# A change to a kernel

A Trainium2 kernel in raw Bass. Each change is traced through the code before it is run; then its result is given, and at the end why.

## The inputs

The reference program's inputs, by name, type and shape:

~~~text
x: float32 [4, 256, 256]
fside_BxSxS_0: float32 [4, 256, 256]
cond_512: float32 [4, 64]
L0_cond_w: float32 [256]
L0_cond_u: float32 [256]
L0_ffn_weight1: bfloat16 [704, 256]
L0_ffn_weight2: bfloat16 [704, 256]
L0_ffn_weight3: bfloat16 [256, 704]
L1_cond_w: float32 [256]
L1_cond_u: float32 [256]
L1_ffn_router_w: float32 [256, 8]
L1_ffn_gate_w: float32 [8, 256, 256]
L1_ffn_up_w: float32 [8, 256, 256]
L1_ffn_down_w: float32 [8, 256, 256]
L1_ffn_shared_gate_w: float32 [256, 256]
L1_ffn_shared_up_w: float32 [256, 256]
L1_ffn_shared_down_w: float32 [256, 256]
L2_cond_w: float32 [256]
L2_cond_u: float32 [256]
L2_ffn_w_gate: float32 [1024, 256]
L2_ffn_w_up: float32 [1024, 256]
L2_ffn_w_down: float32 [256, 1024]
L2_ffn_ln_weight: float32 [1024]
L3_cond_w: float32 [256]
L3_cond_u: float32 [256]
L3_ffn_ln1_w: float32 [256]
L3_ffn_ln2_w: float32 [256]
L3_ffn_wq: float32 [256, 2048]
L3_ffn_wk: float32 [256, 2048]
L3_ffn_wv: float32 [256, 2048]
L3_ffn_wo: float32 [2048, 256]
L3_ffn_gate_w: float32 [16, 256]
L3_ffn_eg_w: float32 [16, 176, 256]
L3_ffn_eu_w: float32 [16, 176, 256]
L3_ffn_ed_w: float32 [16, 256, 176]
L3_ffn_sg_w: float32 [352, 256]
L3_ffn_su_w: float32 [352, 256]
L3_ffn_sd_w: float32 [256, 352]
~~~

## The kernel

This version passes the check below. Parts that the changes do not touch are left out, as marked.

~~~python
from contextlib import ExitStack
import concourse.bass as bass
from concourse import mybir
F32 = mybir.dt.float32
F32R = mybir.dt.float32r
BF16 = mybir.dt.bfloat16
ALU = mybir.AluOpType
ACT = mybir.ActivationFunctionType
AX = mybir.AxisListType
P = 128
BATCH, SEQ, D = 4, 256, 256
T = BATCH * SEQ
KD = D // P
W = 512
NCH = KD * T // W
LAYERS = 4
# ... lines 17 to 23 left out
BLOCK, SUPER = 64, 32
FF0 = 704
ROWS12 = 2 * FF0 // P
NB = FF0 * D // BLOCK
NSB = NB // SUPER
COLS12 = ROWS12 * D
COLS3 = KD * FF0
F0_TILES = [(f * P, min(P, FF0 - f * P)) for f in range((FF0 + P - 1) // P)]
class Kit:
    def __init__(self, nc):
        self.nc, self.numbers = nc, []
    def numbered(self, name):
        self.numbers.append(self.nc.alloc_semaphore(name=name))
        return self.numbers[-1]
    def clear(self):
        self.nc.clear_and_free_semaphores(self.numbers)
def halves(ap):
    return ap.rearrange("p h t -> p (h t)")
def make_kept(nc, k, sb):
    k.X = sb("X", [P, KD, T], F32)
    k.XC = sb("XC", [P, KD, T], F32)
    k.ONES = sb("ONES", [P, P], F32)
    k.IDB = sb("IDB", [P, P], BF16)
    k.IDF = sb("IDF", [P, P], F32)
def make_gain(nc, k, sb, sem):
    k.V = sb("V", [P, KD, T], F32)
    k.VG = k.V
    k.EK = sb("EK", [P, KD, T], F32)
    k.EKV = sb("EKV", [P, KD, T], F32)
    k.EUK = {layer: sb(f"EUK{layer}", [P, KD, T], F32) for layer in (2, 3)}
    k.GAIN = sb("GAIN", [P, 2, KD, T], F32)
    k.DEC = sb("DEC", [P, LAYERS * KD * BATCH], F32)
# ... lines 56 to 61 stand in the diff
    k.g_w = sem("g_w")
    k.g_scan = sem("g_scan")
    k.g_sum = sem("g_sum")
    k.g_add = sem("g_add")
    k.g_rec = sem("g_rec")
    k.g_done = sem("g_done")
def chunk(t, j):
    return halves(t)[:, bass.ds(j * W, W)]
def gain_layer(c):
    return c // NCH, c % NCH
def gain_summed(c):
    return c // NCH == 0
# ... lines 74 to 80 stand in the diff
    layer, j = gain_layer(c)
    if c >= 2:
# ... lines 83 to 88 stand in the diff
    if c >= 1:
        pe.wait_ge(k.g_done, c)
    pe.wait_ge(k.g_scan, 8 * c + 4)
    pe.wait_ge(k.expo, 4 + layer)
    pe.matmul(den[:], k.IDF[:], k.DF[slot][:], start=True, stop=False)
    pe.matmul(den[:], k.IDF[:], k.DB[slot][:], start=False, stop=False)
    pe.matmul(den[:], k.IDF[:], chunk(k.EUK[layer][:], j), start=False, stop=True).then_inc(k.g_sum, 1)
    pe.wait_ge(k.g_scan, 8 * c + 8)
    pe.wait_ge(k.g_w, c + 1)
    pe.matmul(num[:], k.IDF[:], k.NF[slot][:], start=True, stop=False)
    pe.matmul(num[:], k.IDF[:], k.NB[slot][:], start=False, stop=False)
    pe.matmul(num[:], k.IDF[:], k.WV[:, c % 2], start=False, stop=True).then_inc(k.g_sum, 1)
class GainVector:
    def __init__(self, v, k, c):
        self.v, self.k, self.c, self.slot = v, k, c, gain_slot(c)
        self.layer, self.j = gain_layer(c)
        self.at = 2 * c
    def piece(self, n):
        (self.den_scans, self.num_scans, self.add, self.divide)[n]()
    def both_ways(self, of, fw, bw):
        v, k = self.v, self.k
        for s in range(2):
            at = self.j * W + s * SEQ
            dec = k.DEC[:, self.at + s:self.at + s + 1]
            v.tensor_tensor_scan(fw[:, s * SEQ:(s + 1) * SEQ], dec.to_broadcast([P, SEQ]),
                                 halves(of[:])[:, at:at + SEQ], 0.0, ALU.mult, ALU.add).then_inc(k.g_scan, 1)
            v.tensor_tensor_scan(bw[:, s * SEQ:(s + 1) * SEQ - 1][:, ::-1], halves(of[:])[:, at + 1:at + SEQ][:, ::-1],
                                 dec.to_broadcast([P, SEQ - 1]), 0.0, ALU.add, ALU.mult).then_inc(k.g_scan, 1)
    def den_scans(self):
        v, k, c = self.v, self.k, self.c
        if gain_free(c):
            v.wait_ge(k.g_done, gain_free(c))
        self.both_ways(k.EK, k.DF[self.slot], k.DB[self.slot])
    def num_scans(self):
# ... lines 123 to 144 stand in the diff
        if gain_summed(c):
            v.wait_ge(k.g_sum, 2 * gain_sum_no(c) + 2)
        v.wait_ge(k.g_rec, c + 1)
        v.scalar_tensor_tensor(chunk(k.GAIN[:, self.layer % 2], self.j), k.DF[s][:], 1e8, num,
                               ALU.min, ALU.mult).then_inc(k.g_done, 1)
ORDER = [0, 2, 1, 3]
def cond_scalar(act, k, s, XH=None):
    for n, j in enumerate(ORDER):
        if s.res is not None:
            act.wait_ge(s.res, n + 1)
        if n >= 2:
            act.wait_ge(s.xc, n - 1)
        act.activation(s.SG[:, n % 2], chunk(k.X[:], j), ACT.Sigmoid).then_inc(s.sig, 1)
        if XH is not None and n >= 1:
            cond_high(act, k, s, XH, n - 1)
    if XH is not None:
        cond_high(act, k, s, XH, NCH - 1)
def cond_high(act, k, s, XH, n):
    act.wait_ge(s.xc, n + 1)
    act.activation(chunk(XH[:], ORDER[n]), chunk(k.XC[:], ORDER[n]), ACT.Copy).then_inc(s.xh, 1)
def cond_vector(v, k, s, par, acc=None, XH=None, XL=None):
    def residual(n):
        j = ORDER[n]
        v.tensor_tensor(chunk(k.X[:], j), chunk(k.X[:], j), acc[j][:], ALU.add).then_inc(s.res, 1)
    def low(n):
        v.wait_ge(s.xh, n + 1)
        v.tensor_tensor(chunk(XL[:], ORDER[n]), chunk(k.XC[:], ORDER[n]), chunk(XH[:], ORDER[n]).bitcast(F32),
                        ALU.subtract).then_inc(s.xl, 1)
    if acc is not None:
        residual(0)
        residual(1)
    for n, j in enumerate(ORDER):
        if acc is not None and n + 2 < NCH:
            residual(n + 2)
        v.wait_ge(s.sig, n + 1)
        v.tensor_tensor(chunk(k.XC[:], j), s.SG[:, n % 2], chunk(k.GAIN[:, par], j), ALU.mult).then_inc(s.xc, 1)
        if XL is not None and n >= 1:
            low(n - 1)
    if XL is not None:
        low(NCH - 1)
# ... lines 185 to 192 left out
def layer0(nc, k, io):
    b12, b3 = COLS12 // BLOCK, COLS3 // BLOCK
    NPAIR = 2 * len(F0_TILES)
# ... lines 196 to 198 left out
    with ExitStack() as ctx:
        def sb(name, shape, dt):
            return ctx.enter_context(nc.sbuf_tensor(name, shape, dt))
        def sem(name):
            return k.numbered(name)
        banks = k.banks
        half_banks = [b[:].bitcast(BF16) for b in banks]
        acc = [banks[4 + j] for j in range(NCH)]
        for layer in (0, 1):
            k.EUK[layer] = sb(f"EUK{layer}", [P, KD, T], F32)
        COND = sb("COND", [P, BATCH, 64], F32)
        WU = sb("WU", [P, LAYERS, 2, KD], F32)
# ... lines 211 to 213 left out
        ew = sb("ew", [P, LAYERS * KD], F32)
        base = sb("base", [P, LAYERS * KD], F32)
# ... lines 216 to 239 left out
        scal_d = nc.dram_tensor("block_max", (3 * NB,), BF16).ap()
        deq_d = nc.dram_tensor("block_scale", (3 * NB,), BF16).ap()
        cond = Cond("l0", sb, sem, residual=False)
        with nc.sbuf_tensor("STEP", [P, RING, COLS12], BF16) as STEP:
            pass
# ... lines 245 to 257 left out
        def _(sp):
# ... lines 259 to 262 left out
            sp.wait_ge(bmax, 2)
            sp.dma_start(scal_d[0:2 * NB].rearrange("(t p b) -> p t b", p=P, b=D // BLOCK),
                         blocks(bm[:, 0:b12], D // BLOCK)).then_inc(s_out, 16)
            sp.dma_start(scal_d[2 * NB:3 * NB].rearrange("(t p b) -> p t b", p=P, b=FF0 // BLOCK),
                         blocks(bm[:, b12:], FF0 // BLOCK)).then_inc(s_out, 16)
            sp.wait_ge(s_out, 32)
            sp.dma_start(q_s[:], scal_d.rearrange("(w p b) -> p w b", w=3, b=SUPER)).then_inc(s_in, 16)
            sp.wait_ge(qs, 12)
            sp.dma_start(deq_d.rearrange("(w p b) -> p w b", w=3, b=SUPER), q_d[:]).then_inc(d_out, 16)
            sp.wait_ge(d_out, 16)
            sp.dma_start(blocks(dq[:, 0:b12], D // BLOCK),
                         deq_d[0:2 * NB].rearrange("(t p b) -> p t b", p=P, b=D // BLOCK)).then_inc(d_in, 16)
            sp.dma_start(blocks(dq[:, b12:], FF0 // BLOCK),
                         deq_d[2 * NB:3 * NB].rearrange("(t p b) -> p t b", p=P, b=FF0 // BLOCK)).then_inc(d_in, 16)
        @block.gpsimd
        def _(pool):
            pool.memset(k.IDB[:], 0.0).then_inc(zeroed, 1)
            pool.memset(k.IDF[:], 0.0).then_inc(zeroed, 1)
            pool.wait_ge(zeroed, 2)
            for m in (k.IDB, k.IDF):
                pool.affine_select(out=m[:], in_=m[:], compare_op=ALU.not_equal, fill=1.0, base=0,
                                   pattern=[[-1, P]], channel_multiplier=1).then_inc(consts, 1)
            pool.memset(k.ONES[:], 1.0).then_inc(consts, 1)
            for t in (*k.NB, *k.DB):
                for s in range(2):
                    pool.memset(t[:, (s + 1) * SEQ - 1:(s + 1) * SEQ], 0.0).then_inc(consts, 1)
            pool.memset(WT12[:, :, ROWS12 * P:].bitcast(F32), 0.0).then_inc(consts, 1)
            pool.wait_ge(k.expo, 3)
            pool.wait_ge(k.g_vg, BATCH)
            for j in range(NCH):
                pool.tensor_tensor(chunk(k.EKV[:], j), chunk(k.EK[:], j), chunk(k.VG[:], j), ALU.mult).then_inc(k.g_ekv, 1)
            for c in range(2 * NCH):
                gain_pool(pool, k, c)
        @block.scalar
        def _(act):
            act.dma_start(COND[:].rearrange("p b c -> p (b c)"),
                          io["cond"].to_broadcast([P, BATCH * 64])).then_inc(ld_c, 16)
            act.dma_start(WU[:], io["wu"]).then_inc(ld_c, 16)
            act.wait_ge(factors, 1)
            act.activation(tf[:], tsum[:], ACT.Sigmoid).then_inc(small, 1)
            act.wait_ge(ld_c, 32)
            act.activation(ew[:].rearrange("p (l h) -> p l h", h=KD), WU[:, :, 0, :], ACT.Exp).then_inc(k.expo, 1)
            act.wait_ge(k.expo, 1)
            act.activation(base[:], ew[:], ACT.Exp, scale=-1.0).then_inc(k.expo, 1)
            act.wait_ge(capped, 1)
            act.activation(halves(k.EK[:]), halves(k.EK[:]), ACT.Exp).then_inc(k.expo, 1)
            act.wait_ge(factors, 3 + BATCH)
            act.wait_ge(capped, 1 + KD * LAYERS)
            for b in range(BATCH):
                t = slice(b * SEQ, (b + 1) * SEQ)
                act.activation(k.VG[:, :, t], k.V[:, :, t], ACT.Copy, scale=k.GF[:, b:b + 1]).then_inc(k.g_vg, 1)
            for l in range(LAYERS):
                act.wait_ge(capped, 1 + KD * (l + 1))
                act.activation(halves(k.EUK[l][:]), halves(k.EUK[l][:]), ACT.Exp).then_inc(k.expo, 1)
            for n, (b, at, cnt, h, t) in enumerate([(2, 0, 8, 0, 0), (3, 0, 3, 0, 8), (3, 3, 5, 1, 0), (4, 0, 6, 1, 5)]):
                act.wait_ge(turned, b - 1)
                act.activation(WT12[:, h, t * P:(t + cnt) * P], half_banks[b][:, at * P:(at + cnt) * P],
                               ACT.Copy).then_inc(wt, 1)
            act.wait_ge(turned, 4)
            act.activation(WT3[:, 0:4, :].rearrange("p f d -> p (f d)"), half_banks[5][:, 0:4 * D], ACT.Copy).then_inc(wt, 1)
            act.wait_ge(turned, 5)
            act.activation(WT3[:, 4, :], half_banks[7][:, 0:D], ACT.Copy).then_inc(wt, 1)
            act.activation(WT3[0:64, 5, :], half_banks[7][0:64, D:2 * D], ACT.Copy).then_inc(wt, 1)
            act.wait_ge(ld_x, 16)
            cond_scalar(act, k, cond, XH)
            def high(q):
# ... lines 329 to 333 left out
            for q in range(NPAIR):
# ... lines 335 to 341 left out
            high(NPAIR - 1)
        @block.vector
        def _(v):
            v.wait_ge(ld_c, 32)
            v.tensor_reduce(tsum[:], COND[:], AX.X, ALU.add).then_inc(factors, 1)
# ... lines 347 to 358 left out
            def caps(layers):
                for l in layers:
                    for h in range(KD):
                        v.tensor_scalar(k.EUK[l][:, h], k.V[:, h], WU[:, l, 1, h:h + 1], 30.0,
                                        ALU.add, ALU.min).then_inc(capped, 1)
            caps(range(LAYERS))
            v.wait_ge(small, 1)
            v.wait_ge(k.expo, 2)
            v.tensor_scalar(dfac[:], tf[:], 0.5, 0.5, ALU.mult, ALU.add).then_inc(factors, 1)
# ... lines 368 to 371 left out
            v.tensor_scalar(k.GF[:], tf[:], 0.2, 0.8, ALU.mult, ALU.add).then_inc(factors, 1)
            def scans(c):
                g = GainVector(v, k, c)
                g.den_scans()
                g.num_scans()
            def divide(c):
                GainVector(v, k, c).divide(banks[6][:], banks[7][:])
# ... lines 379 to 387 left out
            v.wait_ge(k.expo, 3)
# ... lines 389 to 391 left out
            divide(0)
            v.wait_ge(s_in, 16)
            v.tensor_reduce(q_sum[:], q_s[:], AX.X, ALU.add).then_inc(qs, 1)
            v.wait_ge(qmean, 1)
            v.tensor_scalar(q_mean[:], banks[6][:, 0:3], 1.0 / NB, None, ALU.mult).then_inc(qs, 1)
# ... lines 397 to 410 left out
            v.tensor_scalar(q_r[:], q_y[:], ROUND, ROUND, ALU.add, ALU.subtract).then_inc(qs, 1)
# ... lines 412 to 416 left out
            v.tensor_tensor(q_d[:], q_z[:], each(q_mean[0:NSB]), ALU.add).then_inc(qs, 1)
            scans(1)
            steps(0, COLS12, 0, 8, 11)
            divide(1)
            scans(2)
            steps(0, COLS12, 0, 11, NSTEP)
            divide(2)
            scans(3)
            v.tensor_tensor(blocks(SC[:, COLS12:], BLOCK), blocks(W3, BLOCK),
                            spread(rbm[:, b12:], BLOCK), ALU.mult).then_inc(scaled, 1)
            v.wait_ge(scaled, 3)
            def dequant(at, cols, where):
                for i, c in enumerate(range(0, cols, W)):
                    w = min(W, cols - c)
                    v.scalar_tensor_tensor(blocks(WQ[:, at + c:at + c + w], BLOCK),
                                           blocks(where[i][:, 0:w], BLOCK), NF4_VALUES[0],
                                           spread(dq[:, (at + c) // BLOCK:(at + c + w) // BLOCK], BLOCK),
                                           ALU.add, ALU.mult).then_inc(quant, 1)
            v.wait_ge(summed, NSTEP)
            v.wait_ge(d_in, 32)
            dequant(0, COLS12, banks[0:nb12])
            steps(COLS12, COLS3, NSTEP, 0, 5)
            divide(3)
            steps(COLS12, COLS3, NSTEP, 5, NSTEP)
            v.wait_ge(summed, 2 * NSTEP)
            dequant(COLS12, COLS3, [banks[5], banks[0], banks[1]])
            v.wait_ge(k.g_done, NCH)
            cond_vector(v, k, cond, 0, None, XH, XL)
            def low(q):
                size = F0_TILES[q // 2][1]
                v.wait_ge(hhi, q + 1)
                v.tensor_tensor(HL[0:size, q % 4], H[0:size, q % 2], HH[0:size, q % 4].bitcast(F32),
                                ALU.subtract).then_inc(hlo, 1)
            def gain_piece(n):
                GainVector(v, k, NCH + n // 4).piece(n % 4)
            for q in range(NPAIR):
                size = F0_TILES[q // 2][1]
                v.wait_ge(silu0, q + 1)
                if q >= 2:
                    v.wait_ge(hlo, q - 1)
                v.tensor_tensor(H[0:size, q % 2], S[0:size, q % 2], banks[2 * (q % 2) + 1][0:size],
                                ALU.mult).then_inc(hmul, 1)
                if q >= 1:
                    low(q - 1)
                if q < 4 * NCH - NPAIR:
                    gain_piece(2 * q)
                    gain_piece(2 * q + 1)
                else:
                    gain_piece(q + 4 * NCH - NPAIR)
            low(NPAIR - 1)
        @block.tensor
        def _(pe):
            pe.wait_ge(consts, 12)
            def sum_steps(n, cols, where, i):
                pe.wait_ge(step, n + 1)
                for b, c in enumerate(range(0, cols, W)):
                    w = min(W, cols - c)
                    mm = pe.matmul(where[b][:, 0:w], k.IDB[:], STEP[:, n % RING, c:c + w],
                                   start=(i == 0), stop=(i == NSTEP - 1))
                mm.then_inc(summed, 1)
            for i in range(NSTEP):
                sum_steps(i, COLS12, banks, i)
                if i == 4:
                    gain_tensor(pe, k, 0, banks[6], banks[7])
                if i == 7:
                    pe.wait_ge(qs, 1)
                    pe.wait_ge(k.g_done, 1)
                    pe.matmul(banks[6][:, 0:3], k.ONES[0:NSB], q_sum[:], start=True, stop=True).then_inc(qmean, 1)
                    pe.wait_ge(qs, 2)
                    gain_tensor(pe, k, 1, banks[6], banks[7])
                if i == 10:
                    gain_tensor(pe, k, 2, banks[6], banks[7])
            gain_tensor(pe, k, 3, banks[6], banks[7])
            pe.wait_ge(quant, nb12)
            for i in range(NSTEP):
                sum_steps(NSTEP + i, COLS3, [banks[5], banks[0], banks[1]], i)
            for idx in range(KD * ROWS12):
                h, t = idx // ROWS12, idx % ROWS12
                mm = pe.transpose(half_banks[2 + idx // 8][:, (idx % 8) * P:(idx % 8 + 1) * P],
                                  WQ[:, t * D + h * P:t * D + (h + 1) * P], k.IDB[:])
                if idx % 8 == 7 or idx == KD * ROWS12 - 1:
                    mm.then_inc(turned, 1)
            pe.wait_ge(quant, nb12 + nb3)
            pe.wait_ge(k.g_done, NCH)
# ... lines 501 to 510 left out
                if q == 0:
                    pe.wait_ge(wt, 7)
                pe.wait_ge(cond.xl, 2 * (n + 1))
                if q >= 2:
                    pe.wait_ge(hmul, q - 1)
                for o in range(2):
                    for i, (h, part) in enumerate([(0, XH), (0, XL), (1, XH), (1, XL)]):
                        mm = pe.matmul(banks[2 * (q % 2) + o][:], WT12[:, h, o * FF0 + f0:o * FF0 + f0 + P],
                                       part[:, h, n * W:(n + 1) * W], start=(i == 0), stop=(i == 3))
                mm.then_inc(gate_up, 1)
            def down(q):
                f, n = q // 2, q % 2
                size = F0_TILES[f][1]
                pe.wait_ge(hhi, q + 1)
                pe.wait_ge(hlo, q + 1)
                for m in range(KD):
                    for part in (HH, HL):
                        mm = pe.matmul(acc[2 * m + n][:], WT3[0:size, f, m * P:(m + 1) * P], part[0:size, q % 4],
                                       start=(f == 0 and part is HH), stop=(f == len(F0_TILES) - 1 and part is HL))
                mm.then_inc(down0, 1)
            for q in range(NPAIR + 2):
                if q < NPAIR:
                    up(q)
                if q >= 2:
                    down(q - 2)
LAG = 2
E1 = 8
F1 = 256
WCOLS1 = 3 * KD * F1
UP1, DOWN1 = KD * F1, 2 * KD * F1
TILES1 = (T + E1 * (P - 1)) // P
RING1 = 3
FIRST_GAIN1 = 2 * NCH
def gain_pieces():
    for c in range(FIRST_GAIN1, LAYERS * NCH):
        for what in ("den", "num", "add", "divide"):
            yield c, what
PIECES1 = list(gain_pieces())
STEPS1 = 4
def pieces_after(j):
    left = len(PIECES1) - STEPS1
    return PIECES1[STEPS1 + left * j // TILES1:STEPS1 + left * (j + 1) // TILES1]
def layer1(nc, k, io):
    NT = T // P
    with ExitStack() as ctx:
        def sb(name, shape, dt):
            return ctx.enter_context(nc.sbuf_tensor(name, shape, dt))
        def sem(name):
            return k.numbered(name)
        banks = k.banks
        acc = [banks[4 + j] for j in range(NCH)]
        WS = sb("WS1", [P, WCOLS1], F32)
        WE = sb("WE1", [P, E1 * WCOLS1], F32)
        RW = sb("RW1", [P, KD, E1], F32)
        PRIO = sb("PRIO1", [P, E1], F32)
        TILE = sb("TILE1", [P, TILES1, E1], F32)
        BEFORE = sb("BEFORE1", [P, P], BF16)
        ALL = sb("ALL1", [P, P], BF16)
        ONE8 = sb("ONE81", [P, E1], F32)
        ZERO = sb("ZERO1", [P, D], F32)
        top = sb("top1", [P, NT], F32)
        EQ = sb("EQ1", [P, NT, E1], F32)
        KEY = sb("KEY1", [P, NT, E1], F32)
        kmax = sb("kmax1", [P, NT], F32)
        HOT = sb("HOT1", [P, NT, E1], BF16)
        score = sb("score1", [P, NT], F32)
        need = sb("need1", [P, E1], F32)
        tiles = sb("tiles1", [P, E1], F32)
        ends = sb("ends1", [P, E1], F32)
        begin = sb("begin1", [P, E1], F32)
        AT = sb("AT1", [P, NT, E1], F32)
# ... lines 582 to 624 left out
            def load(j):
                if j >= RING1:
                    sp.wait_ge(xt_turned, j - RING1 + 1)
                sp.dma_start(XIN[:, j % RING1], xs_d[j * P:(j + 1) * P]).then_inc(x_in[j % RING1], 16)
            sp.wait_ge(scat, 16 * NT)
            for j in range(RING1):
                load(j)
            for j in range(TILES1):
                if j + RING1 < TILES1:
                    load(j + RING1)
                sp.wait_ge(y, j + 1)
                sp.dma_start(ys_d[j * P:(j + 1) * P], YO[:, j % RING1]).then_inc(y_out[j % RING1], 16)
        @block.gpsimd
        def _(pool):
            pool.memset(ZERO[:], 0.0).then_inc(made, 1)
            for e in range(E1):
                pool.memset(PRIO[:, e:e + 1], float(E1 - e)).then_inc(consts, 1)
            pool.memset(ONE8[:], 1.0).then_inc(consts, 1)
            pool.memset(ALL[:], 1.0).then_inc(consts, 1)
            pool.memset(BEFORE[:], 1.0).then_inc(made, 1)
            pool.wait_ge(made, 2)
            pool.affine_select(out=BEFORE[:], in_=BEFORE[:], compare_op=ALU.is_ge, fill=0.0, base=-1,
                               pattern=[[1, P]], channel_multiplier=-1).then_inc(consts, 1)
            for j in range(TILES1):
                pool.memset(TILE[:, j], float(j)).then_inc(consts, 1)
            for c in range(FIRST_GAIN1, FIRST_GAIN1 + 2):
                gain_pool(pool, k, c)
            pool.wait_ge(zeroed, 16)
            pool.wait_ge(pos, 10)
            for t in range(NT):
# ... lines 655 to 662 stand in the diff
                pool.indirect_dma_start(YG[:, t], None, ys_d, bass.IndirectOffsetOnAxis(ap=SLOT[:, t:t + 1], axis=0)
                                        ).then_inc(y_in[t], 16)
        @block.scalar
        def _(act):
            cond_scalar(act, k, cond)
            act.wait_ge(rt, 1)
            act.activation(score[:], top[:], ACT.Sigmoid).then_inc(sc, 1)
            act.wait_ge(sc, 1)
            act.wait_ge(turned, 1)
            for t in range(NT):
                act.activation(XTOK[:, t], banks[t // 2][:, (t % 2) * D:(t % 2 + 1) * D], ACT.Copy,
                               scale=score[:, t:t + 1]).then_inc(xtok, 1)
            for q in range(4):
                act.wait_ge(s_up, q + 1)
                if q >= 2:
                    act.wait_ge(s_h, q - 1)
                act.activation(SS[:, q % 2], shared_banks[q % 2][0][:], ACT.Silu).then_inc(s_silu, 1)
            def turn(j):
                act.wait_ge(xt_turned, j + 1)
                if j >= 2:
                    act.wait_ge(up, j - 1)
                act.activation(XT[:, j % 2], banks[2][:, 0:KD * P], ACT.Copy).then_inc(xt, 1)
            def product(j):
                act.wait_ge(h_turned, j + 1)
                if j >= 2:
                    act.wait_ge(down, j - 1)
                act.activation(HF[:, j % 2], banks[3][:, 0:F1], ACT.Copy).then_inc(hf, 1)
            def result(j):
                act.wait_ge(down, j + 1)
                if j >= RING1:
# ... lines 693 to 710 left out
        def _(v):
            cond_vector(v, k, cond, 1, acc)
            v.wait_ge(logits, 1)
            v.tensor_reduce(top[:], lg, AX.X, ALU.max).then_inc(rt, 1)
            v.wait_ge(rt, 1)
            v.tensor_tensor(EQ[:], lg, each(top[:]), ALU.is_equal).then_inc(rt, 1)
            v.wait_ge(rt, 2)
            v.wait_ge(consts, E1 + 3 + TILES1)
            v.tensor_tensor(KEY[:], EQ[:], over_tokens(PRIO[:]), ALU.mult).then_inc(rt, 1)
            v.wait_ge(rt, 3)
            v.tensor_reduce(kmax[:], KEY[:], AX.X, ALU.max).then_inc(rt, 1)
            v.wait_ge(rt, 4)
            v.tensor_tensor(HOT[:], KEY[:], each(kmax[:]), ALU.is_equal).then_inc(rt, 1)
            v.wait_ge(hot_sum, 1)
            v.tensor_scalar(need[:], total, 63.5, 1.0 / P, ALU.add, ALU.mult).then_inc(pos, 1)
            v.wait_ge(pos, 1)
            v.tensor_scalar(tiles[:], need[:], ROUND, ROUND, ALU.add, ALU.subtract).then_inc(pos, 1)
            v.wait_ge(pos, 2)
            v.tensor_tensor_scan(ends[:], ONE8[:], tiles[:], 0.0, ALU.mult, ALU.add).then_inc(pos, 1)
            v.wait_ge(pos, 3)
            v.tensor_tensor(begin[:], ends[:], tiles[:], ALU.subtract).then_inc(pos, 1)
            v.tensor_tensor(PAST[:], ends[:].rearrange("p (o e) -> p o e", o=1).to_broadcast([P, TILES1, E1]), TILE[:],
                            ALU.is_le).then_inc(pos, 1)
            v.wait_ge(pos, 4)
            v.scalar_tensor_tensor(AT[:], over_tokens(begin[:]), float(P), rank, ALU.mult, ALU.add).then_inc(pos, 1)
            v.wait_ge(pos, 5)
            v.tensor_reduce(which[:], PAST[:], AX.X, ALU.add).then_inc(pos, 1)
            v.wait_ge(pos, 6)
            v.tensor_tensor(AT[:], AT[:], HOT[:], ALU.mult).then_inc(pos, 1)
            v.wait_ge(pos, 8)
            v.tensor_reduce(place[:], AT[:], AX.X, ALU.add).then_inc(pos, 1)
            v.wait_ge(pos, 9)
            v.tensor_copy(SLOT[:], place[:]).then_inc(pos, 1)
            v.tensor_scalar(EID[:], which[:], float(E1 - 1), float(WCOLS1), ALU.min, ALU.mult).then_inc(pos, 1)
            def piece(c, what):
                g = GainVector(v, k, c)
                if what == "den":
                    g.den_scans()
                elif what == "num":
                    g.num_scans()
                elif what == "add":
                    g.add()
                else:
                    g.divide()
            for q in range(STEPS1):
                v.wait_ge(s_silu, q + 1)
                v.tensor_tensor(HS[:, q], SS[:, q % 2], shared_banks[q % 2][1][:], ALU.mult).then_inc(s_h, 1)
                piece(*PIECES1[q])
            for j in range(TILES1):
                v.wait_ge(silu, j + 1)
                if j >= 2:
                    v.wait_ge(h_turned, j - 1)
                v.tensor_tensor(HT[:, j % 2], ST[:, j % 2], banks[j % 2][:, F1:2 * F1], ALU.mult).then_inc(h, 1)
                for c, what in pieces_after(j):
                    piece(c, what)
        @block.tensor
        def _(pe):
            pe.wait_ge(cond.xc, NCH)
            pe.wait_ge(r_in, 16)
            for t in range(NT):
                for i in range(KD):
                    mm = pe.matmul(lg[:, t], k.XC[:, i, t * P:(t + 1) * P], RW[:, i], start=(i == 0), stop=(i == KD - 1))
            mm.then_inc(logits, 1)
            for t in range(NT):
                for i in range(KD):
                    mm = pe.transpose(banks[t // 2][:, (t % 2) * D + i * P:(t % 2) * D + (i + 1) * P],
                                      k.XC[:, i, t * P:(t + 1) * P], k.IDF[:])
            mm.then_inc(turned, 1)
            def shared_up(q):
                f, n = q // 2, q % 2
                for o in range(2):
                    for i in range(KD):
                        at = o * UP1 + i * F1 + f * P
                        mm = pe.matmul(shared_banks[q % 2][o][:], WS[:, at:at + P], k.XC[:, i, n * W:(n + 1) * W],
                                       start=(i == 0), stop=(i == KD - 1))
                mm.then_inc(s_up, 1)
            pe.wait_ge(ws_in, 16)
            shared_up(0)
            pe.wait_ge(rt, 5)
            pe.wait_ge(consts, E1 + 3)
            pe.matmul(rank[:], BEFORE[:], HOT[:], start=True, stop=False, skip_group_check=True)
            for t in range(NT - 1):
                after = HOT[:, t:t + 1].to_broadcast([P, NT - 1 - t, E1])
                pe.matmul(rank[:, t + 1:], ALL[:], after, start=False, stop=(t == NT - 2), skip_group_check=True)
            for t in range(NT):
                mm = pe.matmul(total, ALL[:], HOT[:, t], start=(t == 0), stop=(t == NT - 1), skip_group_check=True)
            mm.then_inc(hot_sum, 1)
# ... lines 798 to 855 left out
            for m in range(KD):
                for n in range(2):
                    if m == 0:
                        pe.wait_ge(y, TILES1 - (TILES1 - 1 - n) % 2)
                    else:
                        pe.wait_ge(k.g_done, LAYERS * NCH)
# ... lines 862 to 873 left out
def layer2(nc, k, io):
    NT = T // P
    with ExitStack() as ctx:
        def sb(name, shape, dt):
            return ctx.enter_context(nc.sbuf_tensor(name, shape, dt))
        def sem(name):
            return k.numbered(name)
# ... lines 881 to 924 left out
        def _(pool):
            pool.wait_ge(wsc, 2)
            pool.tensor_scalar(RAW[:, 2], RAW[:, 2], SW[:, 2:3], ROUND, ALU.mult, ALU.add).then_inc(dround, 1)
# ... lines 928 to 982 left out
        def _(v):
            cond_vector(v, k, cond, 0, [banks[4 + j] for j in range(NCH)])
# ... lines 985 to 995 left out
            for t in range(NT):
                v.tensor_scalar(Q32[:, t], banks[t // 2][:, (t % 2) * D:(t % 2 + 1) * D], SX[:, t:t + 1], ROUND,
                                ALU.mult, ALU.add).then_inc(q32, 1)
# ... lines 999 to 1007 left out
            for m in range(2):
                v.tensor_scalar(RAW[:, m], RAW[:, m], SW[:, m:m + 1], ROUND, ALU.mult, ALU.add).then_inc(wsc, 1)
# ... lines 1010 to 1025 left out
            v.tensor_scalar(ms[:], ss[:], 1.0 / FF2, 1e-6, ALU.mult, ALU.add).then_inc(post, 1)
# ... lines 1027 to 1044 left out
            for t in range(NT):
                v.tensor_scalar(H[:, t], H[:, t], s2[:, t:t + 1], ROUND, ALU.mult, ALU.add).then_inc(hr, 1)
# ... lines 1047 to 1053 left out
        def _(pe):
            pe.wait_ge(cond.xc, NCH)
# ... lines 1056 to 1111 left out
GROUPS = HEADS // 2
GCOL = 512
EPS3 = 1e-6
class Norm:
# ... lines 1116 to 1126 left out
    def scalar(self, act, k):
        act.wait_ge(self.mean, 1)
        act.activation(self.rt[:], self.ms[:], ACT.Sqrt).then_inc(self.root, 1)
        for n in range(NCH):
            act.wait_ge(self.xn, n + 1)
            j = ORDER[n]
            act.activation(chunk(self.XH[:], j), chunk(self.HN[:], j), ACT.Copy).then_inc(self.xh, 1)
    def vector(self, v, k, LN):
        v.wait_ge(self.sums, 1)
        v.tensor_scalar(self.ms[:], k.banks[0][:, 0:T // P], 1.0 / D, EPS3, ALU.mult, ALU.add).then_inc(self.mean, 1)
        v.wait_ge(self.root, 1)
        v.reciprocal(self.rstd[:], self.rt[:]).then_inc(self.rec, 1)
        for n in range(NCH):
            j = ORDER[n]
            v.wait_ge(self.spread, n // 2 + 1)
            v.scalar_tensor_tensor(chunk(self.HN[:], j), chunk(k.XC[:], j), LN[:, self.col, j // 2:j // 2 + 1],
# ... lines 1143 to 1145 left out
        self.low(v, NCH - 1)
    def low(self, v, n):
        v.wait_ge(self.xh, n + 1)
        j = ORDER[n]
        v.tensor_tensor(chunk(self.XL[:], j), chunk(self.HN[:], j), chunk(self.XH[:], j).bitcast(F32),
# ... lines 1151 to 1172 left out
def steps_of(g):
    last = isinstance(g, int) and g == GROUPS - 1
    for step in PLAN:
        kind, n = step[0], int(step[1:])
        if kind == "D":
            if not last:
                yield "C", n, g + 1
        else:
            yield kind, n, g
def layer3_cond(nc, k):
    with ExitStack() as ctx:
# ... lines 1184 to 1191 left out
        def _(v):
            cond_vector(v, k, cond, 1, [k.banks[4 + j] for j in range(NCH)])
def layer3_attention(nc, k, io):
    scale = float(HD) ** -0.5
    with ExitStack() as ctx:
        def sb(name, shape, dt):
            return ctx.enter_context(nc.sbuf_tensor(name, shape, dt))
        def sem(name):
            return ctx.enter_context(nc.semaphore(name))
# ... lines 1201 to 1232 left out
        def evacuate(eng, g, c, do):
            eng.wait_ge(proj, 12 * g + c + 1)
            if later(g):
                if c < 4:
                    eng.wait_ge(scores, 8 * (g - 1) + 4)
                elif c < 8:
# ... lines 1239 to 1251 left out
        def split_low(pool, g, slot):
            for m in range(4):
                pool.wait_ge(w_high, 4 * g + (m + 1))
                c = slice(m * GCOL, (m + 1) * GCOL)
                pool.tensor_tensor(WL[:, slot, c], RAW[:, slot, c], WH[:, slot, c].bitcast(F32),
# ... lines 1257 to 1268 left out
        def split_high(act, g, count, slot, m):
            act.wait_ge(raw_in[slot], 16 * count)
# ... lines 1271 to 1273 left out
            act.activation(WH[:, slot, c], RAW[:, slot, c], ACT.Copy).then_inc(w_high, 1)
# ... lines 1275 to 1313 left out
        def _(v):
# ... lines 1315 to 1320 left out
            def body(g, u, r):
                for kind, n, to in steps_of(g):
# ... lines 1323 to 1327 left out
                    if kind == "S":
# ... lines 1329 to 1331 left out
                        for i, (a, b) in enumerate(((0, P), (P, 3 * P))):
                            v.tensor_tensor_reduce(EX[:, s, a:b], banks[2 + s][:, a:b], MASK[:, 2 * P - (b - a):],
                                                   1.0, NEG, ALU.add, ALU.max,
# ... lines 1335 to 1351 left out
                    if kind == "W":
                        v.wait_ge(wo, 4 * g + n + 1)
                        v.tensor_tensor(chunk(k.XC[:], n), chunk(k.XC[:], n), banks[n % 2][:], ALU.add).then_inc(added, 1)
# ... lines 1355 to 1358 left out
        def _(pe):
            norm.tensor(pe, k)
            def project(g, slot, n):
                s = n % 2
                if n == 0:
                    pe.wait_ge(w_low, 4 * (g + 1))
                    if not later(g):
                        pe.wait_ge(norm.xl, NCH)
                if n in (4, 5) and later(g):
                    pe.wait_ge(added, 4 * g - 5 + n)
                elif n >= 2 or later(g):
                    pe.wait_ge(evac[s], 6 * g + n // 2)
                if 4 <= n < 8:
                    for t in (2 * (n - 4), 2 * (n - 4) + 1):
                        passes = [(h, x, w) for h in range(KD) for x, w in ((XH, WH), (XL, WH), (XH, WL))]
                        for i, (h, x, w) in enumerate(passes):
                            at = 2 * GCOL + h * 2 * HD
                            mm = pe.matmul(banks[s][:, (t % 2) * 2 * HD:(t % 2 + 1) * 2 * HD],
                                           x[:, h, t * P:(t + 1) * P], w[:, slot, at:at + 2 * HD],
                                           start=(i == 0), stop=(i == len(passes) - 1))
                else:
# ... lines 1380 to 1382 left out
                    for i, (h, x, w) in enumerate(passes):
                        at = (c2 // 2) * GCOL + (h * 2 + head) * HD
                        mm = pe.matmul(banks[s][:], w[:, slot, at:at + HD], x[:, h, half * W:(half + 1) * W],
                                       start=(i == 0), stop=(i == len(passes) - 1))
                mm.then_inc(proj, 1)
            def output(slot, n, heads):
                m, half = n // 2, n % 2
                for head in heads:
                    for i, (w, x) in enumerate(((WH, AH), (WH, AL), (WL, AH))):
                        at = 3 * GCOL + head * D + m * P
                        mm = pe.matmul(banks[n % 2][:], w[:, slot, at:at + P], x[:, head, half * W:(half + 1) * W],
                                       start=(head == 0 and i == 0), stop=(head == 1 and i == 2))
                return mm
            def body(g, u, r):
                slot = 0 if u is None else (1 + u) % 2
                last = isinstance(g, int) and g == GROUPS - 1
                for kind, n, to in steps_of(g):
# ... lines 1400 to 1402 left out
                    if kind == "C":
                        project(to, slot if n >= 4 else 1 - slot, n)
# ... lines 1405 to 1432 left out
                    if kind == "P":
                        pe.wait_ge(al, 8 * g + 4)
                        pe.wait_ge(evac[s], 6 * g + (6 if last else 8))
                        output(slot, n, (0,))
                    if kind == "W":
# ... lines 1438 to 1441 left out
                        output(slot, n, (1,) if n < 2 else (0, 1)).then_inc(wo, 1)
# ... lines 1443 to 1455 left out
def pieces(c):
    at, end = c * P, min((c + 1) * P, TAILS3)
    while at < end:
        which, lo = divmod(at, TAIL3)
        n = min(TAIL3 - lo, end - at)
        yield at - c * P, n, which // 2, which % 2, lo
# ... lines 1462 to 1468 left out
class Packed:
    TWS = 3
    def __init__(self, nc, k, sb, sem, weights, routed_d, XH, XL):
# ... lines 1472 to 1488 left out
        for i in range(UNITS3):
            n = 2 if i < PAIRS3 else 2 * sum(len(list(pieces(2 * (i - PAIRS3) + f))) for f in range(len(chunks_of(i))))
            raw[i % 2] += 16 * n
            self.raw_count[i] = raw[i % 2]
        for w in range(1, SETS3):
            tw[w % self.TWS] += 16 * (2 if w < PAIRS3 else len(list(pieces(w - PAIRS3))))
            self.tw_count[w] = tw[w % self.TWS]
    def load_raw(self, sp, i):
        slot = i % 2
        if i >= 2:
            sp.wait_ge(self.w_low, 3 * (i - 1))
        up = self.RAW[:, slot, 0:2 * GC3].rearrange("p (o r) -> p o r", r=2 * P)
        if i < PAIRS3:
            sp.dma_start(up, self.weights[i][:, 0:4 * 3 * P].rearrange("p (o r) -> p o r", r=3 * P)[:, :, 0:2 * P]
                         ).then_inc(self.raw_in[slot], 16)
            sp.dma_start(self.RAW[:, slot, 2 * GC3:], self.weights[i][:, 12 * P:12 * P + 2 * D]).then_inc(
                self.raw_in[slot], 16)
            return
        for f in range(len(chunks_of(i))):
            for at, n, pair, which, lo in pieces(2 * (i - PAIRS3) + f):
                r = 2 * P + which * HEAD3 + lo
                sp.dma_start(up[:, :, f * P + at:f * P + at + n],
                             self.weights[pair][:, 0:4 * 3 * P].rearrange("p (o r) -> p o r", r=3 * P)[:, :, r:r + n]
                             ).then_inc(self.raw_in[slot], 16)
                r = which * HEAD3 + lo
                sp.dma_start(self.RAW[at:at + n, slot, 2 * GC3 + f * D:2 * GC3 + (f + 1) * D],
                             self.weights[pair][r:r + n, 12 * P + 2 * D:]).then_inc(self.raw_in[slot], 16)
    def load_tw(self, sp, w):
        slot = w % self.TWS
# ... lines 1518 to 1521 left out
        else:
            parts = [(at, n, pair, which) for at, n, pair, which, lo in pieces(w - PAIRS3)]
        for at, n, pair, which in parts:
            row = 2 * (pair - 1) + which if pair else EXPERTS3
            sp.dma_start(self.TW[at:at + n, slot], self.routed_d[row:row + 1].to_broadcast([n, T])).then_inc(
                self.tw_in[slot], 16)
# ... lines 1528 to 1637 left out
def layer3_experts(nc, k, io):
    NT = T // P
    with ExitStack() as ctx:
        def sb(name, shape, dt):
            return ctx.enter_context(nc.sbuf_tensor(name, shape, dt))
        def sem(name):
            return ctx.enter_context(nc.semaphore(name))
# ... lines 1645 to 1697 left out
        def _(v):
# ... lines 1699 to 1706 left out
            v.tensor_reduce(tot[:], PR[:], AX.X, ALU.add).then_inc(rt, 1)
# ... lines 1708 to 1722 left out
            v.tensor_reduce(tot[:], CW[:], AX.X, ALU.add).then_inc(rt, 1)
# ... lines 1724 to 1729 left out
        def _(pe):
            norm.tensor(pe, k)
            pe.wait_ge(norm.xl, NCH)
# ... lines 1733 to 1749 left out
def store(nc, k, io):
    with ExitStack() as ctx:
# ... lines 1752 to 1756 left out
        def _(v):
            for n, j in enumerate(ORDER):
                v.tensor_tensor(chunk(k.XC[:], j), chunk(k.XC[:], j), k.banks[4 + j][:], ALU.add).then_inc(owned, 1)
                v.wait_ge(owned, n + 1)
                v.tensor_tensor(chunk(k.X[:], j), chunk(k.X[:], j), chunk(k.XC[:], j), ALU.add).then_inc(added, 1)
        @block.sync
        def _(sp):
            for n, j in enumerate(ORDER):
                sp.wait_ge(added, n + 1)
                sp.dma_start(io["out"][:, j * W:(j + 1) * W], chunk(k.X[:], j)).then_inc(sent, 16)
            sp.wait_ge(sent, 16 * NCH)
# ... lines 1768 to 1782 left out
def kernel(**inputs):
# ... lines 1784 to 1796 left out
    host = {
# ... lines 1798 to 1800 left out
        "wu": np.stack([np.stack([vector(a[f"L{l}_cond_{n}"]) for n in "wu"], 1) for l in range(LAYERS)], 1),
# ... lines 1802 to 1804 left out
    host["l1_experts"] = np.stack([
        np.concatenate([flat(rows(g)), flat(rows(u)), flat(rows(d))], 1)
        for g, u, d in [(a["L1_ffn_shared_gate_w"], a["L1_ffn_shared_up_w"], a["L1_ffn_shared_down_w"])]
        + list(zip(a["L1_ffn_gate_w"], a["L1_ffn_up_w"], a["L1_ffn_down_w"]))])
# ... lines 1809 to 1842 left out
~~~

## The check

Each version is built for the chip and then run in the instruction-level simulator with its race detector on. The run must end, and the outputs must be finite and agree with the reference within bounds. A version can fail by a data race, a semaphore race, a deadlock, NaN or inf, wrong values, a read of memory that it has not written, or a refusal by the build. The simulator fills memory that was never written with NaN and refuses most reads of bytes that still belong to an earlier tile.

## Change 1, to the kernel above

~~~diff
--- before.py
+++ after.py
@@ -56,6 +56,8 @@
     k.GF = sb("GF", [P, BATCH], F32)
     k.WV = sb("WV", [P, 2, W], F32)
     k.NF, k.NB, k.DF, k.DB = [[sb(f"{n}{i}", [P, W], F32) for i in range(2)] for n in ("NF", "NB", "DF", "DB")]
+    k.g_both = sem("g_both")
+    k.g_all = sem("g_all")
     k.expo = sem("expo")
     k.g_vg = sem("g_vg")
     k.g_ekv = sem("g_ekv")
@@ -74,7 +76,7 @@
 def gain_sum_no(c):
     return sum(gain_summed(i) for i in range(c))
 def gain_slot(c):
-    return c % 2 if gain_summed(c) else 0
+    return c % 2
 def gain_free(c):
     return max([i + 1 for i in range(c) if gain_slot(i) == gain_slot(c)], default=0)
 def gain_pool(pool, k, c):
@@ -83,6 +85,17 @@
         pool.wait_ge(k.g_done, c - 1)
     pool.wait_ge(k.expo, 4 + layer)
     pool.tensor_tensor(k.WV[:, c % 2], chunk(k.EUK[layer][:], j), chunk(k.VG[:], j), ALU.mult).then_inc(k.g_w, 1)
+def gain_queue(pool, k, c):
+    layer, j = gain_layer(c)
+    slot = gain_slot(c)
+    n = c - gain_sum_no(c)
+    pool.wait_ge(k.g_scan, 8 * c + 8)
+    pool.dma_start(k.DF[slot][:], k.DB[slot][:], accum_op=ALU.add).then_inc(k.g_both, 16)
+    pool.dma_start(k.NF[slot][:], k.NB[slot][:], accum_op=ALU.add).then_inc(k.g_both, 16)
+    pool.wait_ge(k.g_both, 32 * n + 32)
+    pool.wait_ge(k.g_w, c + 1)
+    pool.dma_start(k.DF[slot][:], chunk(k.EUK[layer][:], j), accum_op=ALU.add).then_inc(k.g_all, 16)
+    pool.dma_start(k.NF[slot][:], k.WV[:, c % 2], accum_op=ALU.add).then_inc(k.g_all, 16)
 def gain_tensor(pe, k, c, den, num):
     layer, j = gain_layer(c)
     slot = gain_slot(c)
@@ -123,22 +136,12 @@
         self.v.wait_ge(self.k.g_ekv, self.j + 1)
         self.both_ways(self.k.EKV, self.k.NF[self.slot], self.k.NB[self.slot])
     def add(self):
-        v, k, c, s = self.v, self.k, self.c, self.slot
-        n = 4 * (c - gain_sum_no(c))
-        v.wait_ge(k.g_scan, 8 * c + 8)
-        v.tensor_tensor(k.DF[s][:], k.DF[s][:], k.DB[s][:], ALU.add).then_inc(k.g_add, 1)
-        v.tensor_tensor(k.NF[s][:], k.NF[s][:], k.NB[s][:], ALU.add).then_inc(k.g_add, 1)
-        v.wait_ge(k.expo, 4 + self.layer)
-        v.wait_ge(k.g_add, n + 1)
-        v.tensor_tensor(k.DF[s][:], k.DF[s][:], chunk(k.EUK[self.layer][:], self.j), ALU.add).then_inc(k.g_add, 1)
-        v.wait_ge(k.g_w, c + 1)
-        v.wait_ge(k.g_add, n + 2)
-        v.tensor_tensor(k.NF[s][:], k.NF[s][:], k.WV[:, c % 2], ALU.add).then_inc(k.g_add, 1)
+        pass
     def divide(self, den=None, num=None):
         v, k, c, s = self.v, self.k, self.c, self.slot
         if den is None:
             den, num = k.DF[s][:], k.NF[s][:]
-            v.wait_ge(k.g_add, 4 * (c - gain_sum_no(c)) + 4)
+            v.wait_ge(k.g_all, 32 * (c - gain_sum_no(c) + 1))
         else:
             v.wait_ge(k.g_sum, 2 * gain_sum_no(c) + 1)
         v.reciprocal(k.DF[s][:], den).then_inc(k.g_rec, 1)
@@ -655,8 +658,10 @@
                 pool.wait_ge(xtok, t + 1)
                 pool.indirect_dma_start(xs_d, bass.IndirectOffsetOnAxis(ap=SLOT[:, t:t + 1], axis=0), XTOK[:, t],
                                         None).then_inc(scat, 16)
-            for c in range(FIRST_GAIN1 + 2, LAYERS * NCH):
-                gain_pool(pool, k, c)
+            for c in range(FIRST_GAIN1, LAYERS * NCH):
+                if c >= FIRST_GAIN1 + 2:
+                    gain_pool(pool, k, c)
+                gain_queue(pool, k, c)
             for n in range(RING1):
                 pool.wait_ge(y_out[n], 16 * len(range(n, TILES1, RING1)))
             for t in range(NT):
~~~

### Trace

1. The diff, hunk by hunk.
   - `make_gain`: two new semaphores, `k.g_both` and `k.g_all`, allocated through `sem`.
   - `gain_slot(c)`: now `c % 2` for every chunk. It picks among `DF`, `DB`, `NF`, `NB` slots 0 and 1, and feeds `gain_free`.
   - New `gain_queue(pool, k, c)`: four accumulating DMAs per chunk on the Pool queue. It touches `DF`, `DB`, `NF`, `NB`, `EUK`, `WV`, waits on `g_scan`, `g_both`, `g_w`, and increments `g_both` and `g_all`.
   - `GainVector.add`: body replaced by `pass`. Four adds and the waits on `g_scan`, `expo`, `g_add`, `g_w` go.
   - `divide`: with `den is None`, waits on `g_all` at `32 * (c - gain_sum_no(c) + 1)` in place of `g_add`.
   - `layer1` Pool stream: after the scatters, a loop over c = 8..15 calls `gain_pool` from c = 10 and `gain_queue` for every c.

2. Constants. `NCH = KD * T // W` = 2 * 1024 / 512 = 4. `gain_summed(c)` is true for c = 0..3 only. For c >= 4, `gain_sum_no(c)` = 4. `FIRST_GAIN1` = 8, `LAYERS * NCH` = 16. Chunks 4..15 therefore take the unsummed path through `divide` with no arguments.

3. Slots. c = 4 takes slot 0, and `gain_free(4)` is the last i below 4 with slot 0, i = 2, giving 3: `v.wait_ge(k.g_done, 3)`. c = 5 takes slot 1; `gain_free(5)` = 4. c = 6 gives 5, c = 15 gives 14. Each reuse waits for the divide of the chunk two back. Both slots exist: the list comprehension makes `for i in range(2)`. Is the last column of each half of `DB1` and `NB1`, which the backward scan does not write, filled? `for t in (*k.NB, *k.DB)` memsets columns 255 and 511 in all four tiles. Those bytes are defined before any whole-tile read, so the slot change is sound.

4. Legality of the new DMAs. Source and destination are SBUF fp32, [128, 512], and `DF`/`DB`, `DF`/`EUK`, `NF`/`NB`, `NF`/`WV` match in shape. The Trainium skill's DMA page says accumulate during a DMA is SWDGE only, that is, from GpSimd. The calls are `pool.dma_start(..., accum_op=ALU.add)`, with no cast and no PSUM operand. Legal by that rule.

5. The order inside `gain_queue`. The DMA page warns that an accumulate beside another access of the same bytes loses a write. Do the two adds into `DF[slot]` overlap? For c = 8, n = 4: the first pair raises `g_both` by 32, and `pool.wait_ge(k.g_both, 160)` stands before the second pair. If chunks 4..7 had given 128, 160 means both of the first pair landed in full. The wait counts every increment issued so far, so no later DMA can fill it. That orders the pair soundly, on the condition that chunks 4..7 were queued. n is counted from chunk 4, not from chunk 8, so the next thing to settle is who queues chunks 4..7.

6. Callers of the unsummed path for c = 4..7. They are in `layer0`: `def gain_piece(n): GainVector(v, k, NCH + n // 4).piece(n % 4)`. `F0_TILES` has (704 + 127) // 128 = 6 entries, so `NPAIR` = 12 and `4 * NCH - NPAIR` = 4. By hand:
   - q = 0: `gain_piece(0)` is `den_scans` for c = 4, `gain_piece(1)` is `num_scans` for c = 4.
   - q = 1: `gain_piece(2)` is `add` for c = 4, now `pass`; `gain_piece(3)` is `divide` for c = 4.
   - q = 2, 3: chunk 5. q = 4..11: pieces 8..15, chunks 6 and 7.
   
   The `divide` of c = 4 gets `den=None` from `piece`, so it runs `v.wait_ge(k.g_all, 32 * (4 - 4 + 1))`, a wait for 32.

7. Question: does anything raise `g_all` in `layer0`? Its only increments are the last two lines of `gain_queue`. The `layer0` Pool stream ends with `for c in range(2 * NCH): gain_pool(pool, k, c)`, directly followed by `@block.scalar`; no line is left out between them, and no hunk changes it. `gain_pool` ends in `.then_inc(k.g_w, 1)` only. The hunk offsets (+2, then +11, then -10, totalling +3, matching `-655` to `+658`) leave no room for another inserted line before the last hunk. So `g_all` stays 0 throughout `layer0`.

8. Could the Pool engine run ahead into `layer1` and supply it? The same `layer0` loop reaches c = 6, where `if c >= 2:` leads to `pool.wait_ge(k.g_done, c - 1)` = 5. `g_done` is 4 after `divide(3)`, and the fifth increment is at the end of the stuck `divide` of c = 4. Pool stops at c = 6, before any line of `layer1`. No assumption about a barrier between blocks is needed. Even the first `gain_queue`, c = 8, would need `g_scan` at 72, and Vector has given 8 * 5 = 40 by then (chunks 0..4), and `g_both` at 160 with only 32 given.

9. What the stall does to the other engines. Vector is stopped at q = 1 after its multiply and `low(0)`; `hmul` stays at 2. PE needs `pe.wait_ge(hmul, q - 1)`, which at q = 4 is 3, and stops there at the latest. All wait on Vector, whose wait has no reachable increment. The cycle holds on every schedule.

10. Earlier faults before that point? Chunks 0..3 use `c % 2` as before and go through `g_sum` from the PE, unchanged. The scans of c = 4 write slot 0 after `g_done` at 3. `chunk(k.EKV)` reads wait `g_ekv`. No new DMA is issued at all before the stall, so none of the accumulating DMAs can race first. Removal of the `g_scan` wait in `add` exposes nothing here, since `divide` never reaches its reciprocal.

11. `layer1` for completeness. Chunk 8 is queued after the scatters; those need `pos` at 10, `zeroed` at 16 and `xtok`. Vector passes its `pos` instructions before its first piece, and `xtok` comes from Scalar and the PE transposes, so no cycle shows there in the printed lines. `g_all` for c + 1 is raised only after scans that follow `divide(c)` on Vector, so that count is unambiguous. `WV[:, c % 2]` is overwritten for c + 2 only after `g_done` at c + 1. These places would work if the counts of chunks 4..7 existed.

12. Weighing. The slot change, the DMA legality and the `layer1` ordering close. The certain fault is that `divide` for c = 4 in `layer0` waits `g_all` >= 32, while `gain_queue` is called only in `layer1` for c = 8..15, which Pool cannot reach. Two further semaphores are a small addition, and nothing printed suggests a build refusal. The forecast is a hang in `layer0`, Vector at q = 1, with Pool held at chunk 6.

Verdict before the run: it deadlocks (chance of passing: 2 in 100).

### Result

The version deadlocked.

~~~text
DeadlockException: Deadlock detected!
simulate(): machine quiescent with 16 timeline(s) still parked — deadlock:
  Core 0: PL waits for DVE, DVE waits for PL.
  Core 0: PL is stuck at I-110 (EventSemaphore, just before kernel.py:87): g_done (Sem110) is 4 and must be >= 5. DVE I-456 (TensorScalarPtr, kernel.py:151) would add 1, but comes 1 instruction after I-454, where DVE is stuck; 11 more instructions would add to it.
  Core 0: DVE is stuck at I-454 (Reciprocal, kernel.py:147): g_all (Sem101) is 0 and must be >= 32. PL I-1152 (DMACopy, kernel.py:97) would add 16, but comes 61 instructions after I-110, where PL is stuck; 15 more instructions would add to it.
  Core 0: PE is stuck at I-850 (Matmult, kernel.py:531): hlo_0
~~~

## Trying a fix

Step 7 found it: nothing in `layer0` raises `g_all`, so DVE's divide of chunk 4 finds 0 against 32, and PL waits on `g_done` at 4 for 5. The PE line is cut. Chunks 4 to 7 need `gain_queue` in `layer0`, which also supplies the `g_both` base that chunk 8 expects.

~~~diff
--- before.py
+++ after.py
@@ -297,4 +297,6 @@
             for c in range(2 * NCH):
                 gain_pool(pool, k, c)
+                if c >= NCH:
+                    gain_queue(pool, k, c)
         @block.scalar
         def _(act):
~~~

Chunk 4 is queued once `g_scan` reaches 40, before Pool asks for `g_done` at 5, so its divide can pass. Chunks 4 to 7 bring both counts to 128, and chunk 8 then waits for 160. Each accumulate pair completes before the next, and scans of chunk c + 1 follow the divide of c. The memsets are ordered through `consts`, PE and `g_done`. The remaining risk is the untested accumulating DMAs in `layer1` and its left-out lines. Chance of passing: 86 in 100.

The patched version passed the check.

The run confirms that the patched version finishes with outputs within bounds under the race detector; it was not run on a chip. The patch cures the fault by issuing the missing DMAs, and the adds stay off Vector. It gives up an overlap: Pool's multiply into `WV` for chunks 5 to 7 now also stands behind the previous chunk's `g_scan` and `g_both` waits. The printed code shows no other place to mend.

## Why change 1 failed

The rule comes from the code: a wait ends only if some reachable instruction raises its semaphore. In the earlier kernel Vector's own `add` raised `g_add` before this `divide`, and of Pool it needed only `g_w`, which `gain_pool` supplies in `layer0`. A chip would hang too: the Trainium skill's page on debugging hangs lists unsatisfiable semaphore waits as a cause.

The trace in hindsight. The forecast was right, by the real cause. Steps 6 and 7 decided it and hold, and step 8 gave the Pool side exactly. Step 9 placed PE's stop only "at the latest" at its fifth trip. By the code, `down(1)` in the fourth trip needs `hlo` at 2 while only `low(0)` has run, which agrees with the message naming `hlo_0`. Step 11, on `layer1`, was out of reach in the failing version; the patched version ran through it and passed, once chunks 4 to 7 had their counts. No deciding step rested on left-out lines.

To carry over. When work moves from one engine to another behind a shared helper, list every caller of the helper that now waits, in every layer, and check that the new producer is issued for each of those chunks before its own stream blocks on their result.
